# A change to a kernel

A Trainium2 kernel in raw Bass. Each change is traced through the code before it is run; then its result is given, and at the end why.

## The inputs

From the reference program:

~~~python
kernel_name = 'mk_adj_ffn_d1_adj_r2_c386f8'
~~~

The reference program's inputs, by name, type and shape:

~~~text
x: float32 [64, 128, 128]
adj: int32 [64, 128, 128]
L0_gnn_weight: float32 [3, 128, 128]
L0_gnn_w_ih: float32 [384, 128]
L0_gnn_w_hh: float32 [384, 128]
L0_gnn_b_ih: float32 [384]
L0_gnn_b_hh: float32 [384]
L0_ffn_W1: float32 [128, 512]
L0_ffn_b1: float32 [512]
L0_ffn_Wg: float32 [512, 8]
L0_ffn_bg: float32 [8]
L0_ffn_Wd: float32 [8, 512, 128]
L0_ffn_bd: float32 [8, 128]
~~~

## The kernel

This version passes the check below. Parts that the changes do not touch are left out, as marked.

~~~python
import concourse.bass as bass
from concourse import mybir
from contextlib import ExitStack
fp32 = mybir.dt.float32
f32r = mybir.dt.float32r
bf16 = mybir.dt.bfloat16
i32 = mybir.dt.int32
u32 = mybir.dt.uint32
ALU = mybir.AluOpType
ACT = mybir.ActivationFunctionType
AX = mybir.AxisListType
P = 128
GR = 4
NT = GR * P
LAYERS = 3
QUAD = 4
UNITS = QUAD * LAYERS
def build(nc, x, adj, W, w_ih, w_hh, b_ih, b_hh, W1, b1, Wg, bg, Wd, bd, out):
    GRAPHS = x.shape[0]
    GROUPS = GRAPHS // GR
    QUADS = GROUPS // QUAD
    TOK = GRAPHS * P
    HID = W1.shape[1]
    KC = HID // P
    CT = P // KC
    E = Wd.shape[0]
    EPS = 1e-5
    REGION = TOK + P
    ROW = P + 4
    MEAN, RSTD, PROB, TOKEN = P, P + 1, P + 2, P + 3
# ... lines 31 to 34 left out
    EARLY = 9
# ... lines 36 to 39 left out
    sorted_rows = nc.dram_tensor("sorted_rows", ((E + 1) * REGION, ROW), fp32).ap()
    ctx = ExitStack()
    with ctx:
        def sb(name, shape, dt=fp32):
            return ctx.enter_context(nc.sbuf_tensor(name, shape, dt))
# ... lines 45 to 51 stand in the diff
        wT = sb("wT", [P, 6, P])
        whh_hi, whh_lo = sb("whh_hi", [P, 3 * P], f32r), sb("whh_lo", [P, 3 * P], f32r)
        wf_hi, wf_lo = sb("wf_hi", [P, LAYERS, 3 * P], f32r), sb("wf_lo", [P, LAYERS, 3 * P], f32r)
        w1raw = sb("w1raw", [P, HID])
        w1_hi, w1_lo = sb("w1_hi", [P, HID], f32r), sb("w1_lo", [P, HID], f32r)
        b1c = sb("b1c", [P, KC])
# ... lines 58 to 61 left out
        bi, bh = sb("bi", [P, 3]), sb("bh", [P, 3])
        bsum = sb("bsum", [P, 3])
        xrow = sb("xrow", [P, GRAPHS, ROW])
        xres = xrow[:, :, 0:P]
        adj_i = sb("adj_i", [P, GRAPHS, P], i32)
        A = sb("A", [P, QUAD, NT], f32r)
        hT = sb("hT", [P, QUAD, NT])
        hT_hi, hT_lo = sb("hT_hi", [P, QUAD, NT], f32r), sb("hT_lo", [P, QUAD, NT], f32r)
        hn_hi, hn_lo = sb("hn_hi", [P, 2, NT], f32r), sb("hn_lo", [P, 2, NT], f32r)
        ag_hi, ag_lo = sb("ag_hi", [P, 2, NT], f32r), sb("ag_lo", [P, 2, NT], f32r)
        r_sb, cand = sb("r_sb", [P, 2, NT]), sb("cand", [P, 2, NT])
        n_sb, diff = sb("n_sb", [P, 2, NT]), sb("diff", [P, 2, NT])
        z_sb = sb("z_sb", [P, QUAD, NT])
        xn = sb("xn", [P, QUAD, NT])
        stats = sb("stats", [P, QUAD, GR, 6])
        mv = sb("mv", [P, QUAD, GR, 2])
        ids = sb("ids", [P, GRAPHS], i32)
        lgT = sb("lgT", [P, NT])
        pick = sb("pick", [P, E])
# ... lines 81 to 88 stand in the diff
        ecap = sb("ecap", [P, E])
        base = sb("base", [P, E])
        iot = sb("iot", [P, GR * E], i32)
        ecap_i = sb("ecap_i", [P, E], i32)
        tri_i = sb("tri_i", [P, E, E], i32)
        tri = sb("tri", [P, E, E])
        slot_i, slot = sb("slot_i", [P, 1], i32), sb("slot", [P, 1])
# ... lines 96 to 108 left out
        HT = adj_f[:, 0:2 * KC * NT].rearrange("p (b k n) -> p b k n", b=2, k=KC)
# ... lines 110 to 114 left out
        bank = [ctx.enter_context(nc.psum_tensor(f"bank{i}", [P, NT], fp32)) for i in range(8)]
        pR, pZ, pGH, pGI, pAG, pT, pF, pX = bank
        w_in = sem("w_in")
        ffn_in = sem("ffn_in")
        padded = sem("padded")
        b_in = sem("b_in")
        data_in = sem("data_in")
        passed = sem("passed")
        c_id, c_msk, c_gp, c_dv = sem("c_id"), sem("c_msk"), sem("c_gp"), sem("c_dv")
        wt_ps, wt_sb, wf_ps = sem("wt_ps"), sem("wt_sb"), sem("wf_ps")
        whi_done, wlo_done = sem("whi_done"), sem("wlo_done")
        w1_hi_done, w1_lo_done = sem("w1_hi_done"), sem("w1_lo_done")
        hh_ps, r_ps, z_ps, in_ps, ag_ps, t_ps, f_ps = (
            sem(n) for n in ("hh_ps", "r_ps", "z_ps", "in_ps", "ag_ps", "t_ps", "f_ps"))
        aghi_ok, r_ok, z_ok, n_ok, hnhi_ok, hthi_ok, h0_ok, h0hi_ok, x0hi_ok = (
            sem(n) for n in ("aghi_ok", "r_ok", "z_ok", "n_ok", "hnhi_ok", "hthi_ok", "h0_ok", "h0hi_ok", "x0hi_ok"))
        aglo_ok, h_ok, hnlo_ok, h0lo_ok, rhn_ok, cand_ok, x1_ok, adj_ok = (
            sem(n) for n in ("aglo_ok", "h_ok", "hnlo_ok", "h0lo_ok", "rhn_ok", "cand_ok", "x1_ok", "adj_ok"))
        bn_ok, mv_ok, var_ok, rstd_ok, xn_ok = (sem(n) for n in ("bn_ok", "mv_ok", "var_ok", "rstd_ok", "xn_ok"))
        diff_ok, zd_ok, htlo_ok, x0lo_ok = (sem(n) for n in ("diff_ok", "zd_ok", "htlo_ok", "x0lo_ok"))
        g_bn, g_mv, g_rstd, g_xn, g_t, g_xhi, g_xlo, g_w1, g_h, g_lg, g_lgT, g_pick = (
            sem("g_" + n) for n in ("bn", "mv", "rstd", "xn", "t", "xhi", "xlo", "w1", "h", "lg", "lgT", "pick"))
        g_dve, g_sh, g_oh, g_th, g_rk, g_prob, g_pos, g_out, g_pdve, g_place, g_base = (
            sem("g_" + n) for n in ("dve", "sh", "oh", "th", "rk", "prob", "pos", "out", "pdve", "place", "base"))
        g_tok, g_nw = sem("g_tok"), sem("g_nw")
        g_early, g_late = g_out, sem("g_out_late")
        tb, t_ch, tab_ps, tab_ok, pad_ok = sem("tb"), sem("t_ch"), sem("tab_ps"), sem("tab_ok"), sem("pad_ok")
        t_made, t_ends, t_zero, t_used, t_late = (sem("t_" + n) for n in ("made", "ends", "zero", "used", "late"))
        e_in, e_xn, e_t, e_xhi, e_xlo, e_w1, e_h, e_y, e_yb, e_yo, e_out = (
            sem("e_" + n) for n in ("in", "xn", "t", "xhi", "xlo", "w1", "h", "y", "yb", "yo", "out"))
# ... lines 145 to 147 left out
        def hold(eng, s, value):
            if not isinstance(value, int) or value > 0:
# ... lines 150 to 177 stand in the diff
            return 0 <= s < n
        FFN_LOADS = 16 * 6
# ... lines 180 to 228 left out
        def _(pool):
# ... lines 230 to 241 left out
            nc.gpsimd.iota(ids[:], [[P, GRAPHS]], base=0, channel_multiplier=1).then_inc(c_gp, 1)
            nc.gpsimd.iota(iot[:], [[0, GR], [-1, E]], base=E, channel_multiplier=0).then_inc(c_gp, 1)
            nc.gpsimd.iota(ecap_i[:], [[1, E]], base=0, channel_multiplier=0).then_inc(c_gp, 1)
            nc.gpsimd.iota(tri_i[:], [[1, E], [-1, E]], base=0, channel_multiplier=0).then_inc(c_gp, 1)
            nc.gpsimd.iota(slot_i[:], [[0, 1]], base=0, channel_multiplier=1).then_inc(c_gp, 1)
            nc.gpsimd.memset(padrow[:, 0:TOKEN], 0.0).then_inc(c_gp, 1)
# ... lines 248 to 287 stand in the diff
                    pool.wait_ge(g_prob, g + 1)
                    pool.wait_ge(g_pos, g + 1)
                    settle(pool)
                    for j in range(GR):
                        nc.gpsimd.indirect_dma_start(
                            out=sorted_rows, out_offset=bass.IndirectOffsetOnAxis(ap=pos[:, g, j:j + 1], axis=0),
                            in_=xrow[:, g * GR + j, :], in_offset=None).then_inc(g_early if g < EARLY else g_late, 16)
            def step(s):
                if inside(s - 1, SGROUPS):
                    b = (s - 1) % 2
                    pool.wait_ge(e_home, s)
                    for j in range(GR):
                        pool.wait_ge(e_yo, (s - 1) * GR + j + 1)
                        settle(pool)
                        nc.gpsimd.indirect_dma_start(
# ... lines 303 to 310 stand in the diff
        @block.tensor
        def _(pe):
# ... lines 313 to 318 left out
            for k, o in ((0, pR), (1, pZ), (2, pGH)):
                for j in range(3):
                    last = nc.tensor.transpose(o[:, j * P:(j + 1) * P], wraw[:, 3 * k + j, :], ident[:])
                last.then_inc(wt_ps, 1)
            pe.wait_ge(wt_sb, 2)
# ... lines 324 to 369 stand in the diff
                if exists(u):
                    if s == -1:
# ... lines 372 to 388 stand in the diff
                    w = slice(k * P, (k + 1) * P)
                    three(HB[k][:], w1_hi[:, w], w1_lo[:, w], hT_hi[:, xb, :], hT_lo[:, xb, :],
# ... lines 391 to 408 stand in the diff
                    hidden(s % 2, (0, 1), g_w1)
                if inside(s - 1, GROUPS):
                    if s == 1:
                        pe.wait_ge(ffn_in, FFN_LOADS)
                    pe.wait_ge(g_h, s * KC)
# ... lines 414 to 449 left out
            def step(s):
                if inside(s, SGROUPS):
                    pe.wait_ge(e_xhi, s + 1)
                    pe.wait_ge(e_xlo, s + 1)
                    if s == 0:
                        pe.wait_ge(g_h, GROUPS * KC)
                    hold(pe, e_h, s * KC)
                    hidden(s % 2, range(KC), e_w1)
                if inside(s + 1, SGROUPS):
                    b = (s + 1) % 2
                    pe.wait_ge(e_xn, (s + 2) * GR)
                    for j in range(GR):
                        last = nc.tensor.transpose(pT[:, j * P:(j + 1) * P], xn[:, b, j * P:(j + 1) * P], ident[:])
                    last.then_inc(e_t, 1)
                if inside(s - 1, SGROUPS):
                    b = (s - 1) % 2
                    o = (pAG, pF)[b]
                    if s - 1 == 0:
                        pe.wait_ge(tab_ok, 1)
                    if s - 1 == 1:
                        pe.wait_ge(g_pos, GROUPS)
                    if s - 1 == EARLY_SG:
                        pe.wait_ge(tab_ok, 2)
                    pe.wait_ge(e_h, s * KC)
                    hold(pe, e_yb, (s - 2) * GR)
                    for j in range(GR):
                        at = pe.value_load(wd_tab[0:1, (s - 1) * GR + j:(s - 1) * GR + j + 1], min_val=0,
                                           max_val=(E - 1) * KC * P)
                        for k in range(KC):
                            last = nc.tensor.matmul(o[:, j * P:(j + 1) * P], HT[:, b, k, j * P:(j + 1) * P],
# ... lines 480 to 487 stand in the diff
                gate_step(s)
            step(-1)
            gate_step(GROUPS)
            step(0)
            step(1)
# ... lines 493 to 498 left out
        def _(act):
# ... lines 500 to 502 left out
            nc.scalar.activation(wT[:, 0:3, :].rearrange("p g e -> p (g e)"), pR[:, 0:3 * P], ACT.Copy).then_inc(wt_sb, 1)
            act.wait_ge(wt_ps, 3)
            nc.scalar.activation(wT[:, 3:6, :].rearrange("p g e -> p (g e)"), pGH[:, 0:3 * P], ACT.Copy).then_inc(wt_sb, 1)
            nc.scalar.activation(whh_hi[:], pZ[:, 0:3 * P], ACT.Copy).then_inc(whi_done, 1)
            for l, o in enumerate((pGI, pAG, pF)):
# ... lines 508 to 558 stand in the diff
                    nc.scalar.activation(lgT[:], pAG[:], ACT.Identity, bias=bg_col[:, 0:1]).then_inc(g_lgT, 1)
                if inside(s - 2, GROUPS):
                    b = (s - 2) % 2
                    act.wait_ge(g_sh, s - 1)
                    hold(act, g_prob, s - 3)
                    nc.scalar.activation(th[:, b, :, :], sh[:, b, :, :], ACT.Tanh, scale=0.5).then_inc(g_th, 1)
                if inside(s, GROUPS):
                    gelus(s % 2, s, (2, 3), g_w1, g_h)
            def step(s):
                if inside(s, SGROUPS):
                    hold(act, e_y, s - 1)
                    gelus(s % 2, s, range(KC), e_w1, e_h)
# ... lines 571 to 578 stand in the diff
            step(0)
            gate_step(GROUPS + 1)
            for s in range(1, SGROUPS):
                step(s)
        @block.vector
        def _(dve):
# ... lines 585 to 608 stand in the diff
                dve.wait_ge(b_in, 32)
                tt(bsum[:], bi[:], bh[:], ALU.add).then_inc(c_dv, 1)
# ... lines 611 to 692 stand in the diff
                if place:
                    dve.wait_ge(g_rk, s - 2)
# ... lines 695 to 701 stand in the diff
                       ALU.subtract).then_inc(g_sh, 1)
                if place:
                    dve.wait_ge(g_place, m + 1)
# ... lines 705 to 711 stand in the diff
                if place:
# ... lines 713 to 719 stand in the diff
                if place:
# ... lines 721 to 755 stand in the diff
                if route:
                    dve.wait_ge(g_pdve, k + 3)
                    red(ssum[:, b, :], ex[:, b, :, :], AX.X, ALU.add).then_inc(g_pdve, 1)
# ... lines 759 to 782 stand in the diff
                dve.wait_ge(tab_ps, nth)
                nc.vector.tensor_copy(tables[:, :, first:first + count],
                                      pX[0:1, P:4 * P].rearrange("o (k p) -> o k p", k=3)[:, :, 0:count]).then_inc(tab_ok, 1)
            def full_blocks():
                tt(nf[:], base[:], ecap[:], ALU.subtract).then_inc(t_ch, 1)
# ... lines 788 to 852 left out
            def step(s):
# ... lines 854 to 863 left out
                if inside(s - 1, SGROUPS):
# ... lines 865 to 877 left out
                    def result(j):
                        dve.wait_ge(e_yb, (s - 1) * GR + j + 1)
                        stt(yo[:, b, j, :], yb[:, b, j, :], rows[:, r, j, PROB:PROB + 1], rows[:, r, j, 0:P],
                            ALU.mult, ALU.add).then_inc(e_yo, 1)
                    product(0)
                    for j in range(1, GR):
# ... lines 884 to 891 stand in the diff
            tabled(0, EARLY_SLOTS, 1)
            for s in range(EARLY + 4, GROUPS - 1):
                gate_step(s)
            step(-2)
            gate_step(GROUPS - 1)
# ... lines 897 to 925 left out
~~~

## The check

Each version is built for the chip and then run in the instruction-level simulator with its race detector on. The run must end, and the outputs must be finite and agree with the reference within bounds. A version can fail by a data race, a semaphore race, a deadlock, NaN or inf, wrong values, a read of memory that it has not written, or a refusal by the build. The simulator fills memory that was never written with NaN and refuses most reads of bytes that still belong to an earlier tile.

## Change 1, to the kernel above

~~~diff
--- before.py
+++ after.py
@@ -45,7 +45,7 @@
         def sem(name):
             return ctx.enter_context(nc.semaphore(name))
         ident = sb("ident", [P, P])
-        half = sb("half", [P, GR])
+        half = sb("half", [P, QUAD * GR])
         before = sb("before", [P, P], bf16)
         ones = sb("ones", [P, P], bf16)
         wraw = sb("wraw", [P, 9, P])
@@ -81,8 +81,7 @@
         sh, mt = (sb(n, [P, 2, GR, E]) for n in ("sh", "mt"))
         oh = sb("oh", [P, 2, GR + 1, E], bf16)
         th, num, den, ex, rk = (sb(n, [P, 2, GR, E]) for n in ("th", "num", "den", "ex", "rk"))
-        nw_v, nw_h, nw_a, nw_y = (sb(n, [P, 4 * GR]) for n in ("nw_v", "nw_h", "nw_a", "nw_y"))
-        nw_i = sb("nw_i", [P, 4 * GR], i32)
+        gstats = sb("gstats", [P, 2, GR, 6])
         mx, mv8, ssum, posf = (sb(n, [P, 2, GR]) for n in ("mx", "mv8", "ssum", "posf"))
         pos = sb("pos", [P, GROUPS, GR], u32)
         rev = sb("rev", [P, GR, E])
@@ -150,28 +149,28 @@
                 eng.wait_ge(s, value)
         def settle(eng):
             eng.sem_inc(passed, 1)
+        UN = UNITS * QUADS
+        KINDS = {"all": (0, 1, 2), "first": (0,), "later": (1, 2), "inner": (0, 1), "last": (2,)}
         def layer(u):
             return (u % UNITS) // QUAD
-        KINDS = {"all": (0, 1, 2), "first": (0,), "later": (1, 2), "inner": (0, 1), "last": (2,)}
-        def made(q, kind, u):
-            n = sum(1 for v in range(u + 1) if layer(v) in KINDS[kind])
-            per = len(KINDS[kind]) * QUAD
-            return n if isinstance(q, int) and q == 0 else q * per + n
-        GATE_AFTER = {3: -6, 4: -5, 5: -4, 6: -3, UNITS - 2: -2, UNITS - 1: -1, UNITS: 0, UNITS + 1: 1}
-        def gnn_steps(eng, step, gate):
-            for s in range(-3, 3):
-                step(0, s, lambda u: u >= 0)
-            with eng.Fori(0, QUADS - 1) as q:
-                for s in range(3, UNITS + 3):
-                    step(q, s, lambda u: True)
-            for s in range(3, UNITS + 3):
-                step(QUADS - 1, s, lambda u: u < UNITS)
-                if s in GATE_AFTER:
-                    gate(GATE_AFTER[s])
+        def exists(u):
+            return 0 <= u < UN
+        def first(u):
+            return exists(u) and layer(u) == 0
+        def made(kind, u):
+            return sum(1 for v in range(u + 1) if layer(v) in KINDS[kind])
+        def group(u):
+            return (u // UNITS) * QUAD + u % QUAD
+        def graph0(u):
+            return group(u) * GR
         def ahead(s):
-            return (3, 2) if s < 3 else (9, 6)
-        def graph0(q, u):
-            return q * (QUAD * GR) + (u // UNITS) * QUAD * GR + (u % QUAD) * GR
+            return (3, 3, 2, 1, 3) if s < 3 else (9, 8, 5, 2, 2)
+        STATS, SCALE, NORMAL, SPLIT, EDGES = range(5)
+        EARLY_STATS = GROUPS - QUAD
+        GATE_STATS = 3 + UNITS
+        def before_gate(g):
+            return GATE_STATS + (g // QUAD) * UNITS + (g % QUAD) * 2
+        FFN_WEIGHTS = UN - 9
         def landed(n, ways):
             return (n // ways + 1) * (GR * 16)
         def inside(s, n):
@@ -248,40 +247,44 @@
             nc.gpsimd.memset(padrow[:, TOKEN:ROW], float(NOBODY)).then_inc(c_gp, 1)
             pool.wait_ge(c_gp, 8)
             nc.gpsimd.memset(used[:, E:E + 1], 0.0).then_inc(t_zero, 1)
-            def step_gnn(q, s, exists):
+            def step_gnn(s):
                 u = s + 1
-                if exists(u) and layer(u) == 0:
-                    hold(pool, x0hi_ok, made(q, "first", u))
-                    settle(pool)
+                if first(u):
+                    hold(pool, x0hi_ok, made("first", u))
                     nc.gpsimd.tensor_tensor(hn_lo[:, u % 2, :], xn[:, u % QUAD, :],
                                             hn_hi[:, u % 2, :].bitcast(fp32), ALU.subtract).then_inc(x0lo_ok, 1)
                 u = s - 1
                 if exists(u):
                     g, b = u % QUAD, u % 2
-                    hold(pool, n_ok, made(q, "all", u))
-                    settle(pool)
+                    hold(pool, n_ok, made("all", u))
                     nc.gpsimd.tensor_tensor(diff[:, b, :], hT[:, g, :], n_sb[:, b, :], ALU.subtract).then_inc(diff_ok, 1)
-                    hold(pool, diff_ok, made(q, "all", u))
-                    settle(pool)
+                    hold(pool, diff_ok, made("all", u))
                     nc.gpsimd.tensor_tensor(diff[:, b, :], z_sb[:, g, :], diff[:, b, :], ALU.mult).then_inc(zd_ok, 1)
+                u = s + ahead(s)[SCALE]
+                if first(u):
+                    var = mv[:, u % QUAD, :, 1]
+                    hold(pool, mv_ok, made("first", u))
+                    nc.gpsimd.tensor_scalar(var, var, EPS, None, ALU.add).then_inc(var_ok, 1)
+                    hold(pool, var_ok, made("first", u))
+                    nc.gpsimd.tensor_tensor(var, var, half[:, 0:GR], ALU.pow).then_inc(rstd_ok, 1)
                 u = s - 2
                 if exists(u) and layer(u) < LAYERS - 1:
                     g = u % QUAD
-                    hold(pool, hthi_ok, made(q, "inner", u))
-                    settle(pool)
+                    hold(pool, hthi_ok, made("inner", u))
                     nc.gpsimd.tensor_tensor(hT_lo[:, g, :], hT[:, g, :], hT_hi[:, g, :].bitcast(fp32),
                                             ALU.subtract).then_inc(htlo_ok, 1)
-                u = s + ahead(s)[0]
-                if exists(u) and layer(u) == 0:
-                    var = mv[:, u % QUAD, :, 1]
-                    hold(pool, mv_ok, made(q, "first", u))
-                    settle(pool)
-                    nc.gpsimd.tensor_scalar(var, var, EPS, None, ALU.add).then_inc(var_ok, 1)
-                    hold(pool, var_ok, made(q, "first", u))
-                    settle(pool)
-                    nc.gpsimd.tensor_tensor(var, var, half[:], ALU.pow).then_inc(rstd_ok, 1)
+                if s in (2 * UNITS, 3 * UNITS, 4 * UNITS):
+                    row_scales(s // UNITS - 2)
+            def row_scales(batch):
+                var = xrow[:, batch * QUAD * GR:(batch + 1) * QUAD * GR, RSTD]
+                pool.wait_ge(g_mv, (batch + 1) * QUAD)
+                nc.gpsimd.tensor_scalar(var, var, EPS, None, ALU.add).then_inc(g_nw, 1)
+                pool.wait_ge(g_nw, batch + 1)
+                nc.gpsimd.tensor_tensor(var, var, half[:], ALU.pow).then_inc(g_rstd, 1)
             def gate_step(s):
                 g = s - 3
+                if s == 8:
+                    row_scales(QUADS - 1)
                 if inside(g, GROUPS):
                     if g == 0:
                         pool.wait_ge(g_tok, 1)
@@ -303,8 +306,9 @@
                             out=h_out, out_offset=bass.IndirectOffsetOnAxis(
                                 ap=home[:, s - 1, j:j + 1], axis=0),
                             in_=yo[:, b, j, :], in_offset=None, bounds_check=TOK - 1, oob_is_err=False).then_inc(e_out[b], 16)
-            gnn_steps(pool, step_gnn, gate_step)
-            for s in range(2, GROUPS + 3):
+            for s in range(-3, UN + 1):
+                step_gnn(s)
+            for s in range(3, GROUPS + 3):
                 gate_step(s)
             for s in range(1, SGROUPS + 1):
                 step(s)
@@ -324,46 +328,48 @@
             for l, o in enumerate((pGI, pAG, pF)):
                 nc.tensor.matmul(o[:, 0:3 * P], wT[:, 3 + l, :], wT[:, 0:3, :].rearrange("p g e -> p (g e)"),
                                  start=True, stop=True).then_inc(wf_ps, 1)
-            def step_gnn(q, s, exists):
+            def step_gnn(s):
                 g, b = s % QUAD, s % 2
                 if exists(s):
                     if layer(s) == 0:
-                        hold(pe, h0hi_ok, made(q, "first", s))
-                        hold(pe, h0lo_ok, made(q, "first", s))
+                        hold(pe, h0hi_ok, made("first", s))
+                        hold(pe, h0lo_ok, made("first", s))
                     else:
-                        hold(pe, hthi_ok, made(q, "inner", s - 4))
-                        hold(pe, htlo_ok, made(q, "inner", s - 4))
+                        hold(pe, hthi_ok, made("inner", s - 4))
+                        hold(pe, htlo_ok, made("inner", s - 4))
                     for k, (o, freed) in enumerate(((pR, r_ok), (pZ, z_ok), (pGH, rhn_ok))):
-                        hold(pe, freed, made(q, "all", s - 1))
+                        hold(pe, freed, made("all", s - 1))
                         w = slice(k * P, (k + 1) * P)
                         last = three(o[:], whh_hi[:, w], whh_lo[:, w], hT_hi[:, g, :], hT_lo[:, g, :],
                                      start=True, stop=(k == 2))
                     last.then_inc(hh_ps, 1)
                 u = s - 3
                 if exists(u) and layer(u) == LAYERS - 1:
-                    hold(pe, h_ok, made(q, "all", u))
-                    if layer(u - 1) == LAYERS - 1:
-                        hold(pe, x1_ok, made(q, "last", u - 1))
+                    hold(pe, h_ok, made("all", u))
+                    hold(pe, x1_ok, made("last", u - 1))
                     for j in range(GR):
                         last = nc.tensor.transpose(pF[:, j * P:(j + 1) * P], hT[:, u % QUAD, j * P:(j + 1) * P], ident[:])
                     last.then_inc(f_ps, 1)
                 u = s + 1
                 if exists(u):
                     if layer(u) == 0:
-                        hold(pe, xn_ok, made(q, "first", u))
+                        hold(pe, xn_ok, made("first", u))
                         src = xn
                     else:
-                        hold(pe, h_ok, made(q, "all", u - 4))
+                        hold(pe, h_ok, made("all", u - 4))
                         src = hT
+                    hold(pe, h0_ok, made("first", u - 1))
                     for j in range(GR):
                         last = nc.tensor.transpose(pT[:, j * P:(j + 1) * P], src[:, u % QUAD, j * P:(j + 1) * P], ident[:])
                     last.then_inc(t_ps, 1)
+                if u == UN:
+                    turned(0)
                 if exists(s):
-                    hold(pe, aghi_ok, made(q, "all", s))
-                    hold(pe, aglo_ok, made(q, "all", s))
+                    hold(pe, aghi_ok, made("all", s))
+                    hold(pe, aglo_ok, made("all", s))
                     for k, (o, done) in enumerate(((pR, r_ps), (pZ, z_ps), (pGI, in_ps))):
                         if k == 2:
-                            hold(pe, cand_ok, made(q, "all", s - 1))
+                            hold(pe, cand_ok, made("all", s - 1))
                         w = slice(k * P, (k + 1) * P)
                         three(o[:], wf_hi[:, layer(s), w], wf_lo[:, layer(s), w], ag_hi[:, b, :], ag_lo[:, b, :],
                               start=(k == 2), stop=True).then_inc(done, 1)
@@ -372,17 +378,23 @@
                         pe.wait_ge(whi_done, LAYERS + 1)
                         pe.wait_ge(wlo_done, LAYERS + 1)
                     if layer(u) == 0:
-                        hold(pe, adj_ok, made(q, "first", u))
-                        hold(pe, x0hi_ok, made(q, "first", u))
-                        hold(pe, x0lo_ok, made(q, "first", u))
+                        hold(pe, adj_ok, made("first", u))
+                        hold(pe, x0hi_ok, made("first", u))
+                        hold(pe, x0lo_ok, made("first", u))
                     else:
-                        hold(pe, hnhi_ok, made(q, "later", u))
-                        hold(pe, hnlo_ok, made(q, "later", u))
+                        hold(pe, hnhi_ok, made("later", u))
+                        hold(pe, hnlo_ok, made("later", u))
                     for j in range(GR):
                         c = slice(j * P, (j + 1) * P)
                         nc.tensor.matmul(pAG[:, c], hn_hi[:, u % 2, c], A[:, u % QUAD, c], start=True, stop=False)
                         last = nc.tensor.matmul(pAG[:, c], hn_lo[:, u % 2, c], A[:, u % QUAD, c], start=False, stop=True)
                     last.then_inc(ag_ps, 1)
+            def turned(g):
+                pe.wait_ge(g_xn, g + 1)
+                hold(pe, g_xlo, g)
+                for j in range(GR):
+                    last = nc.tensor.transpose(pT[:, j * P:(j + 1) * P], xn[:, g % 4, j * P:(j + 1) * P], ident[:])
+                last.then_inc(g_t, 1)
             HB = (pR, pZ, pGH, pGI)
             def hidden(xb, chunks, done):
                 for k in chunks:
@@ -391,18 +403,13 @@
                           start=True, stop=True).then_inc(done, 1)
             def gate_step(s):
                 if inside(s + 1, GROUPS):
-                    b4 = (s + 1) % 4
-                    pe.wait_ge(g_xn, s + 2)
-                    hold(pe, g_xlo, s + 1)
-                    for j in range(GR):
-                        last = nc.tensor.transpose(pT[:, j * P:(j + 1) * P], xn[:, b4, j * P:(j + 1) * P], ident[:])
-                    last.then_inc(g_t, 1)
+                    turned(s + 1)
                 if inside(s, GROUPS):
                     if s == 0:
                         pe.wait_ge(w1_hi_done, 1)
                         pe.wait_ge(w1_lo_done, 1)
                         for read in (r_ok, z_ok, rhn_ok, cand_ok):
-                            pe.wait_ge(read, QUADS * UNITS)
+                            pe.wait_ge(read, UN)
                     pe.wait_ge(g_xhi, s + 1)
                     pe.wait_ge(g_xlo, s + 1)
                     hold(pe, g_h, s * KC - 2)
@@ -480,8 +487,12 @@
                                                     wd_sb[:, bass.ds(at + k * P, P)],
                                                     start=(k == 0), stop=(k == KC - 1))
                     last.then_inc(e_y, 1)
-            gnn_steps(pe, step_gnn, gate_step)
-            for s in range(2, EARLY + 4):
+            for s in range(-3, UN):
+                step_gnn(s)
+            for s in range(3):
+                step_gnn(UN + s)
+                gate_step(s)
+            for s in range(3, EARLY + 4):
                 gate_step(s)
             table(1)
             for s in range(EARLY + 4, GROUPS):
@@ -508,51 +519,63 @@
                 act.wait_ge(wf_ps, l + 1)
                 nc.scalar.activation(wf_hi[:, l, :], o[:, 0:3 * P], ACT.Copy).then_inc(whi_done, 1)
             act.wait_ge(c_dv, 1)
-            def step_gnn(q, s, exists):
-                b = s % 2
+            def new_state(u):
+                hold(act, cand_ok, made("all", u))
+                nc.scalar.activation(n_sb[:, u % 2, :], cand[:, u % 2, :], ACT.Tanh, bias=bi[:, 2:3]).then_inc(n_ok, 1)
+            def rows_high(u):
+                hold(act, xn_ok, made("first", u))
+                nc.scalar.activation(hn_hi[:, u % 2, :], xn[:, u % QUAD, :], ACT.Copy).then_inc(x0hi_ok, 1)
+            def step_gnn(s):
+                b, u = s % 2, s + 1
                 if exists(s):
-                    hold(act, ag_ps, made(q, "all", s))
+                    hold(act, ag_ps, made("all", s))
                     nc.scalar.activation(ag_hi[:, b, :], pAG[:], ACT.Copy).then_inc(aghi_ok, 1)
-                u = s - 1
+                if exists(s - 1):
+                    new_state(s - 1)
+                if s < 3 and first(s + ahead(s)[SPLIT]):
+                    rows_high(s + ahead(s)[SPLIT])
                 if exists(u):
-                    hold(act, cand_ok, made(q, "all", u))
-                    nc.scalar.activation(n_sb[:, u % 2, :], cand[:, u % 2, :], ACT.Tanh, bias=bi[:, 2:3]).then_inc(n_ok, 1)
-                u = s + 1
-                if exists(u) and layer(u) == 0:
-                    hold(act, xn_ok, made(q, "first", u))
-                    nc.scalar.activation(hn_hi[:, u % 2, :], xn[:, u % QUAD, :], ACT.Copy).then_inc(x0hi_ok, 1)
-                u = s - 2
-                if exists(u) and layer(u) < LAYERS - 1:
-                    hold(act, h_ok, made(q, "all", u))
-                    nc.scalar.activation(hT_hi[:, u % QUAD, :], hT[:, u % QUAD, :], ACT.Copy).then_inc(hthi_ok, 1)
-                u = s + 1
-                if exists(u):
-                    hold(act, t_ps, made(q, "all", u))
+                    hold(act, t_ps, made("all", u))
                     if layer(u) == 0:
-                        nc.scalar.activation(hT[:, u % QUAD, :], pT[:], ACT.Copy).then_inc(h0_ok, 1)
                         nc.scalar.activation(hT_hi[:, u % QUAD, :], pT[:], ACT.Copy).then_inc(h0hi_ok, 1)
                     else:
                         nc.scalar.activation(hn_hi[:, u % 2, :], pT[:], ACT.Copy).then_inc(hnhi_ok, 1)
+                if u == UN:
+                    turned_high(0)
                 if exists(s):
-                    hold(act, r_ps, made(q, "all", s))
+                    hold(act, r_ps, made("all", s))
                     nc.scalar.activation(r_sb[:, b, :], pR[:], ACT.Sigmoid, bias=bsum[:, 0:1]).then_inc(r_ok, 1)
-                    hold(act, z_ps, made(q, "all", s))
+                    hold(act, z_ps, made("all", s))
                     nc.scalar.activation(z_sb[:, s % QUAD, :], pZ[:], ACT.Sigmoid, bias=bsum[:, 1:2]).then_inc(z_ok, 1)
+                if first(u):
+                    act.wait_ge(h0lo_ok, made("first", u))
+                    nc.scalar.activation(hT[:, u % QUAD, :], pT[:], ACT.Copy).then_inc(h0_ok, 1)
+                u = s - 2
+                if exists(u) and layer(u) < LAYERS - 1:
+                    hold(act, h_ok, made("all", u))
+                    nc.scalar.activation(hT_hi[:, u % QUAD, :], hT[:, u % QUAD, :], ACT.Copy).then_inc(hthi_ok, 1)
+                if s >= 3 and first(s + ahead(s)[SPLIT]):
+                    rows_high(s + ahead(s)[SPLIT])
+                if s == FFN_WEIGHTS:
+                    act.wait_ge(ffn_in, FFN_LOADS)
+                    nc.scalar.activation(w1_hi[:], w1raw[:], ACT.Copy).then_inc(w1_hi_done, 1)
+            def turned_high(g):
+                act.wait_ge(g_t, g + 1)
+                nc.scalar.activation(hT_hi[:, g % 2, :], pT[:], ACT.Copy).then_inc(g_xhi, 1)
             def gelus(hb, s, chunks, ready, done):
                 for k in chunks:
                     hold(act, ready, s * KC + k + 1)
                     nc.scalar.activation(HT[:, hb, k, :], HB[k][:], ACT.Gelu, bias=b1c[:, k:k + 1]).then_inc(done, 1)
             HB = (pR, pZ, pGH, pGI)
             def gate_step(s):
-                if s == -6:
-                    act.wait_ge(ffn_in, FFN_LOADS)
-                    nc.scalar.activation(w1_hi[:], w1raw[:], ACT.Copy).then_inc(w1_hi_done, 1)
-                if inside(s + 1, GROUPS):
-                    act.wait_ge(g_t, s + 2)
-                    nc.scalar.activation(hT_hi[:, (s + 1) % 2, :], pT[:], ACT.Copy).then_inc(g_xhi, 1)
+                if s > 0 and inside(s + 1, GROUPS):
+                    turned_high(s + 1)
                 if inside(s, GROUPS):
                     hold(act, g_lg, s - 1)
                     gelus(s % 2, s, (0, 1), g_w1, g_h)
+                if s == 0:
+                    turned_high(1)
+                    new_state(UN - 1)
                 if inside(s - 1, GROUPS):
                     act.wait_ge(g_lg, s)
                     hold(act, g_pick, s - 1)
@@ -571,8 +594,9 @@
                 if inside(s + 1, SGROUPS):
                     act.wait_ge(e_t, s + 2)
                     nc.scalar.activation(hT_hi[:, (s + 1) % 2, :], pT[:], ACT.Copy).then_inc(e_xhi, 1)
-            gnn_steps(act, step_gnn, gate_step)
-            for s in range(2, GROUPS):
+            for s in range(-3, UN):
+                step_gnn(s)
+            for s in range(GROUPS):
                 gate_step(s)
             step(-1)
             gate_step(GROUPS)
@@ -585,24 +609,38 @@
             tt, ts = nc.vector.tensor_tensor, nc.vector.tensor_scalar
             stt, red = nc.vector.scalar_tensor_tensor, nc.vector.tensor_reduce
             dve.wait_ge(c_gp, 8)
-            def row_stats(b, graph, bn, bn_at, mv_done):
+            def row_stats(u):
+                dve.wait_ge(data_in, (group(u) + 1) * 32)
                 for j in range(GR):
-                    last = nc.vector.bn_stats(stats[:, b, j, :], xres[:, graph + j, :] if isinstance(graph, int)
-                                              else xres[:, bass.ds(graph + j, 1), :].rearrange("p o c -> p (o c)"))
-                last.then_inc(bn, 1)
-                hold(dve, bn, bn_at)
-                settle(dve)
+                    last = nc.vector.bn_stats(stats[:, u % QUAD, j, :], xres[:, graph0(u) + j, :])
+                last.then_inc(bn_ok, 1)
+            def row_moments(u):
+                dve.wait_ge(bn_ok, made("first", u))
                 for j in range(GR):
-                    last = nc.vector.bn_aggr(mv[:, b, j, :], stats[:, b, j, :])
-                last.then_inc(mv_done, 1)
-            def normalise(b, graph, done):
+                    last = nc.vector.bn_aggr(mv[:, u % QUAD, j, :], stats[:, u % QUAD, j, :])
+                last.then_inc(mv_ok, 1)
+            def normalise(u, j):
+                return stt(xn[:, u % QUAD, j * P:(j + 1) * P], xres[:, graph0(u) + j, :], mv[:, u % QUAD, j, 0:1],
+                           mv[:, u % QUAD, j, 1:2].to_broadcast([P, P]), ALU.subtract, ALU.mult)
+            def gate_stats(g, j):
+                return nc.vector.bn_stats(gstats[:, g % 2, j, :], xres[:, g * GR + j, :])
+            def gate_moments(g):
+                dve.wait_ge(g_bn, g + 1)
                 for j in range(GR):
-                    last = ts(xn[:, b, j * P:(j + 1) * P],
-                              xres[:, graph + j, :] if isinstance(graph, int)
-                              else xres[:, bass.ds(graph + j, 1), :].rearrange("p o c -> p (o c)"),
-                              mv[:, b, j, 0:1], mv[:, b, j, 1:2],
-                              ALU.subtract, ALU.mult)
-                last.then_inc(done, 1)
+                    last = nc.vector.bn_aggr(xrow[:, g * GR + j, MEAN:PROB], gstats[:, g % 2, j, :])
+                last.then_inc(g_mv, 1)
+            def gate_normal(g, j):
+                at = g * GR + j
+                return stt(xn[:, g % 4, j * P:(j + 1) * P], xres[:, at, :], xrow[:, at, MEAN:RSTD],
+                           xrow[:, at, RSTD:PROB].to_broadcast([P, P]), ALU.subtract, ALU.mult)
+            def gate_rows(g):
+                dve.wait_ge(g_rstd, g // QUAD + 1)
+                for j in range(GR):
+                    last = gate_normal(g, j)
+                last.then_inc(g_xn, 1)
+            def turned_low(g):
+                dve.wait_ge(g_xhi, g + 1)
+                tt(hT_lo[:, g % 2, :], pT[:], hT_hi[:, g % 2, :].bitcast(fp32), ALU.subtract).then_inc(g_xlo, 1)
             def weights_low():
                 dve.wait_ge(whi_done, 1)
                 tt(whh_lo[:], pZ[:, 0:3 * P], whh_hi[:].bitcast(fp32), ALU.subtract).then_inc(wlo_done, 1)
@@ -611,82 +649,114 @@
                 for l, o in enumerate((pGI, pAG, pF)):
                     dve.wait_ge(whi_done, l + 2)
                     tt(wf_lo[:, l, :], o[:, 0:3 * P], wf_hi[:, l, :].bitcast(fp32), ALU.subtract).then_inc(wlo_done, 1)
-            def step_gnn(q, s, exists):
-                b = s % 2
-                if exists(s):
-                    hold(dve, aghi_ok, made(q, "all", s))
-                    tt(ag_lo[:, b, :], pAG[:], ag_hi[:, b, :].bitcast(fp32), ALU.subtract).then_inc(aglo_ok, 1)
-                u = s - 2
-                if exists(u):
-                    hold(dve, zd_ok, made(q, "all", u))
+            def step_gnn(s):
+                b, look = s % 2, ahead(s)
+                measured, normal, edges = s + look[STATS], s + look[NORMAL], s + look[EDGES]
+                def state(u):
+                    hold(dve, zd_ok, made("all", u))
                     tt(hT[:, u % QUAD, :], n_sb[:, u % 2, :], diff[:, u % 2, :], ALU.add).then_inc(h_ok, 1)
-                u = s + 1
-                if exists(u):
+                def residual(u):
+                    hold(dve, f_ps, made("last", u))
+                    gx = xres[:, graph0(u):graph0(u) + GR, :]
+                    tt(gx, pF[:].rearrange("p (g n) -> p g n", g=GR), gx, ALU.add).then_inc(x1_ok, 1)
+                def rows_low(u):
                     if layer(u) == 0:
-                        hold(dve, h0hi_ok, made(q, "first", u))
+                        hold(dve, h0hi_ok, made("first", u))
                         tt(hT_lo[:, u % QUAD, :], pT[:], hT_hi[:, u % QUAD, :].bitcast(fp32), ALU.subtract).then_inc(h0lo_ok, 1)
                     else:
-                        hold(dve, hnhi_ok, made(q, "later", u))
+                        hold(dve, hnhi_ok, made("later", u))
                         tt(hn_lo[:, u % 2, :], pT[:], hn_hi[:, u % 2, :].bitcast(fp32), ALU.subtract).then_inc(hnlo_ok, 1)
-                u = s - 3
-                if exists(u) and layer(u) == LAYERS - 1:
-                    hold(dve, f_ps, made(q, "last", u))
-                    gx = xres[:, bass.ds(graph0(q, u), GR), :]
-                    tt(gx, pF[:].rearrange("p (g n) -> p g n", g=GR), gx, ALU.add).then_inc(x1_ok, 1)
+                def adjacency(u):
+                    ts(A[:, u % QUAD, :].rearrange("p (g n) -> p g n", g=GR),
+                       adj_i[:, graph0(u):graph0(u) + GR, :], 0, None, ALU.not_equal).then_inc(adj_ok, 1)
                 if exists(s):
-                    hold(dve, r_ok, made(q, "all", s))
+                    hold(dve, aghi_ok, made("all", s))
+                    tt(ag_lo[:, b, :], pAG[:], ag_hi[:, b, :].bitcast(fp32), ALU.subtract).then_inc(aglo_ok, 1)
+                if exists(s - 2):
+                    state(s - 2)
+                if exists(s - 3) and layer(s - 3) == LAYERS - 1:
+                    residual(s - 3)
+                if s >= 3:
+                    if first(measured):
+                        row_stats(measured)
+                    if first(normal):
+                        dve.wait_ge(rstd_ok, made("first", normal))
+                        normalise(normal, 0)
+                        normalise(normal, 1)
+                    between(s)
+                if exists(s + 1):
+                    rows_low(s + 1)
+                if s + 1 == UN:
+                    turned_low(0)
+                if exists(s):
+                    hold(dve, r_ok, made("all", s))
                     stt(cand[:, b, :], pGH[:], bh[:, 2:3], r_sb[:, b, :], ALU.add, ALU.mult).then_inc(rhn_ok, 1)
-                u = s + ahead(s)[1]
-                if exists(u) and layer(u) == 0:
-                    hold(dve, rstd_ok, made(q, "first", u))
-                    normalise(u % QUAD, graph0(q, u), xn_ok)
-                u = s + ahead(s)[0]
-                if exists(u) and layer(u) == 0:
-                    hold(dve, data_in, made(q, "first", u) * 32)
-                    row_stats(u % QUAD, graph0(q, u), bn_ok, made(q, "first", u), mv_ok)
-                u = s + 3
-                if exists(u) and layer(u) == 0:
-                    ts(A[:, u % QUAD, :].rearrange("p (g n) -> p g n", g=GR),
-                       adj_i[:, bass.ds(graph0(q, u), GR), :], 0, None, ALU.not_equal).then_inc(adj_ok, 1)
+                if s < 3:
+                    if first(normal):
+                        dve.wait_ge(rstd_ok, made("first", normal))
+                        for j in range(GR):
+                            last = normalise(normal, j)
+                        last.then_inc(xn_ok, 1)
+                    if first(measured):
+                        row_stats(measured)
+                        row_moments(measured)
+                    if first(edges):
+                        adjacency(edges)
                 if exists(s):
-                    hold(dve, in_ps, made(q, "all", s))
-                    hold(dve, rhn_ok, made(q, "all", s))
+                    hold(dve, in_ps, made("all", s))
+                    hold(dve, rhn_ok, made("all", s))
                     tt(cand[:, b, :], pGI[:], cand[:, b, :], ALU.add).then_inc(cand_ok, 1)
-                if isinstance(q, int) and s == -2:
+                if s >= 3:
+                    if first(measured):
+                        row_moments(measured)
+                    if first(normal):
+                        normalise(normal, 2)
+                        normalise(normal, 3).then_inc(xn_ok, 1)
+                    if first(edges):
+                        adjacency(edges)
+                    for g in range(EARLY_STATS):
+                        if s == before_gate(g):
+                            dve.wait_ge(x1_ok, g + 1)
+                            gate_stats(g, 0)
+                            gate_stats(g, 1)
+                        if s == before_gate(g) + 1:
+                            gate_stats(g, 2)
+                            gate_stats(g, 3).then_inc(g_bn, 1)
+                if s == -2:
                     weights_low()
-            ROUNDS = 3
-            NEWTON = 4 + 3 * ROUNDS - 1
+            def between(s):
+                for g in range(EARLY_STATS):
+                    if s == before_gate(g) + (4, 3, 3, 2)[g % QUAD]:
+                        gate_moments(g)
+                w = s - FFN_WEIGHTS
+                if w == 0:
+                    dve.wait_ge(c_id, 2)
+                    red(pick[:], ident[:].rearrange("p (k c) -> p c k", k=KC)[:, 0:E, :], AX.X, ALU.add).then_inc(c_dv, 1)
+                    nc.vector.tensor_copy(rev[:].rearrange("p g e -> p (g e)"), iot[:]).then_inc(tb, 1)
+                    ts(tri[:], tri_i[:], 0.0, None, ALU.is_ge).then_inc(t_ch, 1)
+                if w == 1:
+                    dve.wait_ge(w1_hi_done, 1)
+                    tt(w1_lo[:], w1raw[:], w1_hi[:].bitcast(fp32), ALU.subtract).then_inc(w1_lo_done, 1)
+                if w == 2:
+                    nc.vector.tensor_copy(slot[:], slot_i[:]).then_inc(t_ch, 1)
+                    ts(ecap[:], ecap_i[:], float(REGION), None, ALU.mult).then_inc(tb, 1)
+                    ts(base[:], ecap_i[:], float(REGION), None, ALU.mult).then_inc(tb, 1)
+                if w == 5:
+                    nc.vector.tensor_copy(xrow[:, :, TOKEN], ids[:]).then_inc(g_tok, 1)
+                if w in (3, 4, 6):
+                    gate_rows((3, 4, 6).index(w))
             ROUTE, PLACE, SOFT = 3, 3, 4
             def gate_step(s):
-                if s == -6:
-                    dve.wait_ge(c_id, 2)
-                    red(pick[:], ident[:].rearrange("p (k c) -> p c k", k=KC)[:, 0:E, :], AX.X, ALU.add).then_inc(c_dv, 1)
-                    dve.wait_ge(w1_hi_done, 1)
-                    tt(w1_lo[:], w1raw[:], w1_hi[:].bitcast(fp32), ALU.subtract).then_inc(w1_lo_done, 1)
-                    nc.vector.tensor_copy(rev[:].rearrange("p g e -> p (g e)"), iot[:]).then_inc(tb, 1)
-                    ts(tri[:], tri_i[:], 0.0, None, ALU.is_ge).then_inc(t_ch, 1)
-                    nc.vector.tensor_copy(slot[:], slot_i[:]).then_inc(t_ch, 1)
-                    nc.vector.tensor_copy(xrow[:, :, TOKEN], ids[:]).then_inc(g_tok, 1)
-                    ts(ecap[:], ecap_i[:], float(REGION), None, ALU.mult).then_inc(tb, 1)
-                    ts(base[:], ecap_i[:], float(REGION), None, ALU.mult).then_inc(tb, 1)
-                    dve.wait_ge(x1_ok, (QUADS - 1) * QUAD)
                 if s == 2:
                     dve.wait_ge(x1_ok, GROUPS)
                     dve.wait_ge(tb, 3)
                 route, place = inside(s - 2, GROUPS), inside(s - 3, GROUPS)
-                turn, norm, stat = inside(s + 1, GROUPS), inside(s + 2, GROUPS), inside(s + 6, GROUPS)
-                b, d, b2, b6 = (s - 2) % 2, (s - 3) % 2, (s + 2) % 4, (s + 6) % 4
+                turn, norm = inside(s + 1, GROUPS), inside(s + 3, GROUPS)
+                measured = s - 2 + EARLY_STATS
+                stat = s >= 2 and inside(measured, GROUPS)
+                b, d = (s - 2) % 2, (s - 3) % 2
                 n, m, k = (s - 2) * ROUTE, (s - 3) * PLACE, (s - 2) * SOFT
                 lg = pX[:, 0:GR * E].rearrange("p (g e) -> p g e", g=GR)
-                def rows_of(graph):
-                    return xres[:, graph, :]
-                def kept(graph, start, end):
-                    return xrow[:, graph, start:end]
-                def normal(j):
-                    return ts(xn[:, b2, j * P:(j + 1) * P], rows_of((s + 2) * GR + j),
-                              kept((s + 2) * GR + j, MEAN, RSTD), kept((s + 2) * GR + j, RSTD, PROB), ALU.subtract, ALU.mult)
-                def stat_of(j):
-                    return nc.vector.bn_stats(stats[:, b6, j, :], rows_of((s + 6) * GR + j))
                 if route:
                     dve.wait_ge(g_pick, s - 1)
                     red(mx[:, b, :], lg, AX.X, ALU.max).then_inc(g_dve, 1)
@@ -695,7 +765,7 @@
                     tt(rk[:, d, :, :], pF[:, 0:GR * E].rearrange("p (g e) -> p g e", g=GR),
                        base[:].unsqueeze(1).to_broadcast([P, GR, E]), ALU.add).then_inc(g_place, 1)
                 if stat:
-                    stat_of(0)
+                    gate_stats(measured, 0)
                 if route:
                     dve.wait_ge(g_dve, n + 1)
                     tt(sh[:, b, :, :], lg, mx[:, b, :].unsqueeze(2).to_broadcast([P, GR, E]),
@@ -705,7 +775,7 @@
                     tt(base[:], pF[:, GR * E:(GR + 1) * E], base[:], ALU.add).then_inc(g_base, 1)
                     tt(rk[:, d, :, :], rk[:, d, :, :], oh[:, d, 0:GR, :], ALU.mult).then_inc(g_place, 1)
                 if stat:
-                    stat_of(1)
+                    gate_stats(measured, 1)
                 if route:
                     dve.wait_ge(g_sh, s - 1)
                     stt(mt[:, b, :, :], sh[:, b, :, :], 0.0, rev[:], ALU.is_ge, ALU.mult).then_inc(g_dve, 1)
@@ -713,7 +783,7 @@
                     dve.wait_ge(g_place, m + 2)
                     red(posf[:, d, :], rk[:, d, :, :], AX.X, ALU.add).then_inc(g_place, 1)
                 if stat:
-                    stat_of(2)
+                    gate_stats(measured, 2)
                 if route:
                     dve.wait_ge(g_dve, n + 2)
                     red(mv8[:, b, :], mt[:, b, :, :], AX.X, ALU.max).then_inc(g_dve, 1)
@@ -721,35 +791,30 @@
                     dve.wait_ge(g_place, m + 3)
                     nc.vector.tensor_copy(pos[:, s - 3, :], posf[:, d, :]).then_inc(g_pos, 1)
                 if stat:
-                    stat_of(3).then_inc(g_bn, 1)
+                    gate_stats(measured, 3).then_inc(g_bn, 1)
                 if route:
                     dve.wait_ge(g_dve, n + 3)
                     tt(oh[:, b, 0:GR, :], mt[:, b, :, :], mv8[:, b, :].unsqueeze(2).to_broadcast([P, GR, E]),
                        ALU.is_equal).then_inc(g_oh, 1)
                 if stat:
-                    hold(dve, g_bn, s + 7)
-                    settle(dve)
-                    for j in range(GR):
-                        last = nc.vector.bn_aggr(kept((s + 6) * GR + j, MEAN, PROB), stats[:, b6, j, :])
-                    last.then_inc(g_mv, 1)
+                    gate_moments(measured)
                 if turn:
-                    dve.wait_ge(g_xhi, s + 2)
-                    tt(hT_lo[:, (s + 1) % 2, :], pT[:], hT_hi[:, (s + 1) % 2, :].bitcast(fp32), ALU.subtract).then_inc(g_xlo, 1)
+                    turned_low(s + 1)
                 if norm:
-                    dve.wait_ge(g_rstd, (s + 2) // 4 + 1)
-                    normal(0)
+                    dve.wait_ge(g_rstd, (s + 3) // QUAD + 1)
+                    gate_normal(s + 3, 0)
                 if norm:
-                    normal(1)
+                    gate_normal(s + 3, 1)
                 if route:
                     dve.wait_ge(g_th, s - 1)
                     ts(den[:, b, :, :], th[:, b, :, :], -1.0, 1.0, ALU.mult, ALU.add).then_inc(g_pdve, 1)
                 if norm:
-                    normal(2)
+                    gate_normal(s + 3, 2)
                 if route:
                     dve.wait_ge(g_pdve, k + 1)
                     nc.vector.reciprocal(num[:, b, :, :], den[:, b, :, :]).then_inc(g_pdve, 1)
                 if norm:
-                    normal(3).then_inc(g_xn, 1)
+                    gate_normal(s + 3, 3).then_inc(g_xn, 1)
                 if route:
                     dve.wait_ge(g_pdve, k + 2)
                     stt(ex[:, b, :, :], th[:, b, :, :], 1.0, num[:, b, :, :], ALU.add, ALU.mult).then_inc(g_pdve, 1)
@@ -759,24 +824,6 @@
                 if route:
                     dve.wait_ge(g_pdve, k + 4)
                     nc.vector.reciprocal(xrow[:, (s - 2) * GR:(s - 1) * GR, PROB], ssum[:, b, :]).then_inc(g_prob, 1)
-                if stat and b6 == 3:
-                    var = xrow[:, (s + 3) * GR:(s + 7) * GR, RSTD]
-                    hold(dve, g_mv, s + 7)
-                    q = (s + 6) // 4 * NEWTON
-                    ts(nw_v[:], var, EPS, None, ALU.add).then_inc(g_nw, 1)
-                    ts(nw_h[:], var, EPS, -0.5, ALU.add, ALU.mult).then_inc(g_nw, 1)
-                    hold(dve, g_nw, q + 2)
-                    ts(nw_i[:], nw_v[:].bitcast(i32), 1, None, ALU.arith_shift_right).then_inc(g_nw, 1)
-                    hold(dve, g_nw, q + 3)
-                    ts(nw_y[:].bitcast(i32), nw_i[:], -1.0, float(0x5f3759df), ALU.mult, ALU.add).then_inc(g_nw, 1)
-                    for r in range(ROUNDS):
-                        hold(dve, g_nw, q + 4 + 3 * r)
-                        tt(nw_a[:], nw_y[:], nw_h[:], ALU.mult).then_inc(g_nw, 1)
-                        hold(dve, g_nw, q + 5 + 3 * r)
-                        tt(nw_a[:], nw_a[:], nw_y[:], ALU.mult).then_inc(g_nw, 1)
-                        hold(dve, g_nw, q + 6 + 3 * r)
-                        stt(nw_y[:] if r < ROUNDS - 1 else var, nw_a[:], 1.5, nw_y[:], ALU.add, ALU.mult).then_inc(
-                            g_nw if r < ROUNDS - 1 else g_rstd, 1)
                 if place:
                     dve.wait_ge(g_base, s - 2)
             def tabled(first, count, nth):
@@ -884,8 +931,12 @@
                         product(j)
                         result(j - 1)
                     result(GR - 1)
-            gnn_steps(dve, step_gnn, gate_step)
-            for s in range(2, EARLY + 3):
+            for s in range(-3, UN):
+                step_gnn(s)
+            for s in range(3):
+                step_gnn(UN + s)
+                gate_step(s)
+            for s in range(3, EARLY + 3):
                 gate_step(s)
             full_blocks()
             gate_step(EARLY + 3)
~~~

### Trace

1. Hunks in order.
- `half` grows to [P, QUAD*GR]; `nw_*` leaves; `gstats` [P,2,GR,6] arrives.
- `made` and `graph0` lose `q`; `gnn_steps` and its Fori go; `ahead` has five distances; constants `EARLY_STATS`, `FFN_WEIGHTS` and the function `before_gate` arrive.
- Pool: settles dropped, SCALE moved, new `row_scales` on xrow RSTD (`g_mv`, `g_nw`, `g_rstd`).
- PE: hold on `h0_ok` before pT, `turned(0)` at s=UN-1, last three GNN steps interleaved with gates 0 to 2.
- ACT: hT copy now follows `h0lo_ok`; `rows_high`, `new_state`, `turned_high` moved; w1_hi at s=39.
- DVE: normalisation through `stt`, gate statistics for groups 0 to 11 inside the GNN, three early `gate_rows`, Newton block removed, normals three groups ahead.

2. Sizes. `row_scales` runs at s=24, 36, 48 for batches 0, 1, 2 and at gate 8 for QUADS-1. This fits QUADS=4, GROUPS=16, UN=48, and the Pool range(-3, UN+1) does include 48. SBUF: +48 B for `half`, +192 B for `gstats`, -320 B for `nw_*`; no growth beyond rounding.

3. Are all first-layer units covered when `ahead` switches at s=3? First units are 0-3, 12-15, 24-27, 36-39. STATS gives 0..5 for s<3, then 12 onward; SCALE 0..5, then 11 onward; NORMAL -1..4, then 8 onward; SPLIT -2..3, then 5 onward; EDGES 0..5, then 5 onward. Unit 5 is not first, so nothing is skipped or doubled.

4. Start-up. DVE s=-3 makes mv(0) and A(0); Pool s=-3 scales it; DVE s=-2 normalises and then runs `weights_low`. At s=-1 PE transposes into pT, ACT writes hT_hi (h0hi_ok=1), and DVE writes hT_lo (h0lo_ok=1). ACT waits `h0lo_ok`, then copies hT. No cycle: `rows_low(s+1)` stands before DVE's wait for `r_ok`, and ACT issues h0hi before its r and z waits.

5. pT reuse. Could unit 1's transposes overwrite pT while ACT still copies hT(0)? PE holds `h0_ok, made("first", 0)` = 1, and that copy follows h0lo, so both readers are done. For u=4 the value is 4. For u=5 PE at s=3 has already waited for hnhi and hnlo of unit 4. ACT and DVE reads of pT are serial in both branches, so there is no bank collision.

6. hT slot reuse. ACT overwrites hT[u%4] at s=u-1 while unit u-4 in layer 2 is transposed to pF at PE step u-1. Those transposes precede the t transposes, PE completes in order, and ACT waited for `t_ps`. This closes.

7. hn_hi. `rows_high(s+2)` writes slot s%2, last read for unit s. ACT has already waited `ag_ps` = s+1, which covers PE; the low halves were made before that matmul. Pool's hn_lo write follows x0hi_ok, so it inherits the order. For s<3, unit s+1 replaces s-1, also finished.

8. xn and mv. For u=12: moments at s=3, Pool scale at s=4, normalise 0 and 1 at s=7 after `rstd_ok` 5. The mean was written by DVE itself; Pool waited `mv_ok` before raising rstd_ok, so the read-after-write is covered. `stt` takes mean as a [P,1] scalar and rstd as a zero-step second input: (x-mean)*rstd, both in SBUF from partition 0.

9. Gate statistics. `before_gate`: 15,17,19,21; 27..33; 39..45. Residual of group 0 is at s=11 and of group 11 at s=46-12+... recomputed: the last-layer unit of group 11 is 24+8+3=35, so its residual is at s=38, before 45. g_bn rises at 16,18,20,22; moments run at 19,20,22,23. For g=3, g_bn=4 at s=22 and the wait is at 23. The last is g=11: g_bn=12 at 46, moments at 47.

10. gstats has two slots. Does g=2 (written at the end of s=19) clobber g=0? `gate_moments(0)` is in `between(19)`, earlier in the same FIFO. g=3 at 21 follows moments(1) at 20. At gate 2, g=12 follows moments(10) at 46; g=13 at gate 3 follows moments(11) at 47. All are reads before later writes on DVE, closed by DVE's waits on its own `rhn_ok` in between.

11. Pool scales. Batch 0 waits g_mv>=4 (s=23), batch 1 >=8 (s=35), batch 2 >=12 (s=47). Pool s=48 first needs n_ok 48, from `new_state(UN-1)` in ACT gate 0. Batch 3 needs g_mv 16, reached at DVE gate 5, and Pool reaches gate 8 after scattering group 4, which needs g_pos 5 from DVE gate 7. DVE first needs g_rstd 4 at gate 9 (g=12). No cycle. `g_nw` now rises only on Pool, to 1,2,3,4, matching `batch + 1`. `half[:]` is filled in lines left out; its prior [P,GR] use as exponent is visible, its memset is not.

12. Is the xrow RSTD work racing other writers? TOKEN is copied at s=44 across all graphs: different bytes. Batch 0 is ordered by g_rstd 1 at s=42, and batch 1 precedes Pool's s=37 results that DVE waits for. Scatters of a row wait `g_prob`, whose chain goes through gate_normal and g_rstd, so no row leaves before its scale. Batch 3 rows leave from gate 15 on.

13. The hand-over. PE s=47: f(44), `turned(0)` with g_xn 1 (s=42), then the last matmuls. ACT s=47 turned_high(0), DVE s=47 turned_low(0). hT_hi[0] and hT_lo[0] were last read by PE for unit 44, and g_t orders that. DVE then produces cand_ok 48. PE step 48 needs h_ok 46 (DVE s=47) and x1_ok 13. PE gate 0: turned(1), g_xlo 1, then r, z, rhn, cand at 48, then hidden. ACT gate 0: two gelus (g_w1 2), turned_high(1), new_state(47). DVE step 48 needs zd_ok 47 and f_ps 14; gate 0 needs g_xhi 2.

14. Next trips. DVE step 49 needs zd_ok 48, from Pool s=48, from ACT gate 0, which needs only PE gate 0. PE step 49 needs h_ok 47 and x1_ok 14, given by DVE step 48. PE step 50 needs h_ok 48 and x1_ok 15, both from DVE step 49. DVE residual(47) needs f_ps 16, then gate 2 sees x1_ok 16. g_xn reaches 4 at DVE gate 0; PE gate 2 needs exactly 4. All resolve.

15. Banks at the hand-over. pAG is rewritten only after aghi and aglo of unit 47, waited by PE at s=47. pF placement matmuls need one-hots that DVE makes after x1_ok 16. xn: gate 1 writes slot 0 for g=4, read by turned(0), already implied by g_xhi 2.

16. Removed waits. tb still reaches 3 (rev, ecap, base), t_ch keeps tri then slot, and g_tok is raised at s=44. w1_hi at ACT s=39 precedes w1_lo at DVE s=40. The old `x1_ok` wait at gate -6 is replaced by one per group. The `passed` settles were increments; no printed line waits on it. ACT cand, n_sb and diff reuse: n_sb[1] for unit 47 follows cand_ok 48, issued after DVE state(45).

17. Weighing. No fault found. The riskiest new access is Pool's in-place pow on xrow RSTD between DVE's bn_aggr and gate_normal; `pool.wait_ge(g_mv, (batch + 1) * QUAD)` and the DVE wait on `g_rstd` close it. Remaining doubt lies in unseen lines (the fill of `half`, aliases of adj_f). The forecast is a pass.

Verdict before the run: it passes the check (chance of passing: 85 in 100).

### Result

The version passed the check. It also gave the right result on a Trainium2 chip.

## Why change 1 passed

A near version failed with a data race:

~~~text
PsumBankConflict: PSUM bank conflict (core 0): DVE READ(bank5) and the earlier Activation READ(bank5) both use PSUM bank 5, partitions 0-31, and nothing orders them: the earlier instruction is Activation instruction #11 and engine DVE is only synchronized with Activation instructions through #10.
Prior Instruction I-7993 : ACT Activation out=[dt.float32@hT_set:[[2048, 128], [1, 512]]] in=[dt.float32@bank5_set:[[512, 128], [1, 512]], 0, 1, 0] func=ActivationFunctionType.Copy  update:S[h0_ok]++1
[cut]
~~~

From that version to this one:

~~~diff
--- before.py
+++ after.py
@@ -549,4 +549,5 @@
                     nc.scalar.activation(z_sb[:, s % QUAD, :], pZ[:], ACT.Sigmoid, bias=bsum[:, 1:2]).then_inc(z_ok, 1)
                 if first(u):
+                    act.wait_ge(h0lo_ok, made("first", u))
                     nc.scalar.activation(hT[:, u % QUAD, :], pT[:], ACT.Copy).then_inc(h0_ok, 1)
                 u = s - 2
~~~

The easiest break is PSUM bank 5, `pT`. For a first-layer unit, three reads follow the transposes: ACT's copy to `hT_hi`, DVE's subtraction into `hT_lo`, and ACT's copy to `hT`. DVE waits only for `h0hi_ok`. The change moves the `hT` copy after the `hT_hi` copy, and `act.wait_ge(h0lo_ok, made("first", u))` holds it until DVE has finished reading.

The near version lacks only that line. Its message names the ACT copy into `hT` that updates `h0_ok` and a DVE read of bank5. DVE is synchronized only through Activation instruction #10, likely the `hT_hi` copy. The DVE instruction is not named; it is likely the `hT_lo` subtraction at s=-1, where no `r_ps` or `z_ps` wait delays ACT.

In the older kernel the copy to `hT` came before the copy that raised `h0hi_ok`, so DVE's wait covered both ACT reads.

The rule comes from the message and from the Trainium skill's PSUM page: ScalarE and VectorE may not be in one bank and quadrant together, two reads included. PE's hold on `h0_ok` then protects the next transposes. The near version on a chip: not run.

The trace in hindsight. The forecast was right. Steps 4 and 5 decided it: ACT waits `h0lo_ok`, so the two engines' reads of `pT` are serial, and `h0_ok` guards its reuse. Recounted: `made("first", 3)` is 4; group 11's residual falls at s=38 and its moments at s=47; `g_xn` reaches 4 at DVE gate 0, as PE gate 2 requires.

Step 17 ranked the in-place `RSTD` scaling as riskiest; the near run points to bank 5 instead. Steps 11 and 17 left the fill of `half` open, and step 17 the aliases of `adj_f`; both rest on left-out lines. The pass settles them for the simulator, and the right result on the chip shows no harm there.

To carry over. When a change reorders two ScalarE reads of a PSUM bank around the increment that releases a VectorE read of it, check that the later ScalarE read waits for VectorE's read to finish, because two reads also conflict.
